# A change to a kernel

A Trainium2 kernel in raw Bass. Each change is traced through the code before it is run; then its result is given, and at the end why.

## The inputs

From the reference program:

~~~python
kernel_name = 'mk_decoder_postln_d1_seqx_r4_e0d5b6'
~~~

The reference program's inputs, by name, type and shape:

~~~text
x: float32 [2, 1024, 256]
ctx_1024: float32 [2, 77, 256]
mask_BxSxS2_ik1: int32 [2, 1024, 77]
L0_attn_Wq: float32 [256, 256]
L0_attn_Wk: float32 [256, 256]
L0_attn_Wv: float32 [256, 256]
L0_xattn_Wq: float32 [256, 256]
L0_xattn_bq: float32 [256]
L0_xattn_Wk: float32 [256, 256]
L0_xattn_bk: float32 [256]
L0_xattn_Wv: float32 [256, 256]
L0_xattn_bv: float32 [256]
L0_xattn_Wo: float32 [256, 256]
L0_xattn_bo: float32 [256]
L0_ffn_Wg: float32 [256, 8]
L0_ffn_bg: float32 [8]
L0_ffn_W1: float32 [8, 256, 512]
L0_ffn_b1: float32 [8, 512]
L0_ffn_W2: float32 [8, 512, 256]
L0_ffn_b2: float32 [8, 256]
L0_ffn_gamma: float32 [256]
L0_ffn_beta: float32 [256]
~~~

## The kernel

This version passes the check below. Parts that the changes do not touch are left out, as marked.

~~~python
from contextlib import ExitStack
import concourse.bass as bass
from concourse import mybir
ALU = mybir.AluOpType
ACT = mybir.ActivationFunctionType
AX_X = mybir.AxisListType.X
F32 = mybir.dt.float32
BF16 = mybir.dt.bfloat16
I32 = mybir.dt.int32
U32 = mybir.dt.uint32
P = 128
B, S, D = 2, 1024, 256
H, HD = 16, 16
SC = 77
NE, F = 8, 512
NT = B * S // P
C2 = D // P
TG = B * S // 512
GH = 4
NG = H // GH
NGRP = B * NG
KT = S // P
UNITS = 2 * NGRP
# ... lines 24 to 26 left out
EPS = 1e-5
# ... lines 28 to 34 left out
VROWS = [min(P, HALF * SC - c * P) for c in range(VC)]
TURNS = [[(h, c) for c in range(VC - 1)] for h in range(2)] + [[(h, VC - 1) for h in range(2)]]
V_RUNS = []
for _h in range(HALF):
    _s = 0
    while _s < SC:
        _r = _h * SC + _s
        _n = min(SC - _s, P - _r % P)
        V_RUNS.append((_h, _s, _n, _r // P, _r % P))
        _s += _n
MAXROW = 96
KROWS = 98
AHEAD = 6
Q_BLOCKS = ((0, 0, 3), (48, 0, 2), (80, 0, 1))
# ... lines 49 to 55 stand in the diff
def build(nc, t):
    with ExitStack() as ctx:
        def sb(name, shape, dt=F32):
            return ctx.enter_context(nc.sbuf_tensor(name, shape, dt))
        def sem(name):
            return ctx.enter_context(nc.semaphore(name))
        bank = [ctx.enter_context(nc.psum_tensor(f"bank{i}", [P, 512], F32)) for i in range(4, 8)]
        quad = ctx.enter_context(nc.psum_tensor("quad", [P, 4, 512], F32))
        bank = [quad[:, i, :] for i in range(4)] + [b[:, :] for b in bank]
        scratch = {w: nc.dram_tensor(f"{w}_parts", (2 * B, 3, HD, 2 * GH * S), BF16, kind="Internal").ap()
                   for w in "qk"}
        ident = sb("ident", [P, P])
        ident16 = sb("ident16", [P, P], BF16)
        block8 = sb("block8", [P, 8])
        iota8 = sb("iota8", [P, NE])
        w_in = {n: sb(n, [P, C2, D]) for n in ("wq", "wk", "wv", "cwq", "cwk", "cwv", "cwo")}
        xres = sb("xres", [P, NT, D])
        attn = sb("attn", [P, 4, 4, 4, GH * HD])
        acc = attn[:, :, :, :, :].rearrange("p a k q c -> p (a k q c)").rearrange("p (n d) -> p n d", d=D)
        stats = sb("stats", [P, NT, 6])
        lnv = sb("lnv", [P, 8, NT])
        ctxT = sb("ctxT", [P, C2, B * SC])
        k2T = sb("k2T", [P, 2, B * SC])
# ... lines 79 to 86 stand in the diff
        wg = sb("wg", [P, C2, NE])
        bg = sb("bg", [P, NE])
# ... lines 89 to 95 stand in the diff
            return first.enter_context(nc.sbuf_tensor(name, shape, dt))
        xT = sb1("xT", [P, C2, B * S])
        parts = sb1("parts", [P, 3, 3, 512], BF16)
        rest = sb1("rest", [P, 2, 512])
        qstack = [sb1(f"qstack{i}", [P, 2, GH, 512], BF16) for i in range(2)]
        kstack = [sb1(f"kstack{i}", [P, GH, S], BF16) for i in range(2)]
# ... lines 102 to 104 left out
        rowmax = sb1("rowmax", [P, 2, 16])
        negparts = sb1("negparts", [P, 2, 32], BF16)
        negrows = sb1("negrows", [32, 2, P], BF16)
        outT = sb1("outT", [P, 512])
        rden = sb1("rden", [P, 16])
# ... lines 110 to 115 stand in the diff
        x1 = sb2("x1", [P, 4, D])
        x1T = sb2("x1T", [P, C2, 512])
        q2T = sb2("q2T", [P, 2, 512])
        sc2 = sb2("sc2", [P, SR, H, SC])
        max2 = sb2("max2", [P, SR, H])
        sum2 = sb2("sum2", [P, SR, H])
        inv2 = sb2("inv2", [P, SR, H])
# ... lines 123 to 142 stand in the diff
        loaded = {n: sem(n) for n in ("w_loaded", "const_loaded", "x_loaded")}
        xT_loaded = [sem(f"xT_loaded{i}") for i in range(TG)]
        qk_ready, hi_done, rest_done, mid_done, parts_done = map(sem, ("qk_ready", "hi_done", "rest_done", "mid_done", "parts_done"))
        parts_stored = [sem(f"parts_stored{i}") for i in range(3)]
        v_ready, v_done, v_zeroed = sem("v_ready"), sem("v_done"), sem("v_zeroed")
        ones_set = sem("ones_set")
        stack_loaded = [sem(f"stack_loaded{i}") for i in range(2)]
        vslot_loaded = [sem(f"vslot_loaded{i}") for i in range(2)]
        max_ready, max_taken = sem("max_ready"), sem("max_taken")
        neg_hi, neg_parts, neg_turned, neg_rows = map(sem, ("neg_hi", "neg_parts", "neg_turned", "neg_rows"))
        neg_loaded = sem("neg_loaded")
        scores_ready, probs_ready, probs_used = map(sem, ("scores_ready", "probs_ready", "probs_used"))
        o_copied, o_turned, o_recip, o_normed = map(sem, ("o_copied", "o_turned", "o_recip", "o_normed"))
        out_stored = sem("out_stored")
        mask_loaded, mask_step, kbd_done = sem("mask_loaded"), sem("mask_step"), sem("kbd_done")
        cross_ready, k2_done, v2_done = sem("cross_ready"), sem("k2_done"), sem("v2_done")
        chain, y1_done, root_wanted, root_done = map(sem, ("chain", "y1_done", "root_wanted", "root_done"))
        x1_done, x1_turned, x1T_done, x1b_done = map(sem, ("x1_done", "x1_turned", "x1T_done", "x1b_done"))
        v2_placed, v2_zeroed = sem("v2_placed"), sem("v2_zeroed")
        q2_ready, q2_done = sem("q2_ready"), sem("q2_done")
        s2_ready, s2_taken, s2_max, s2_shifted, p2_exp = map(sem, ("s2_ready", "s2_taken", "s2_max", "s2_shifted", "p2_exp"))
        s2_summed, s2_recip, p2_done, p2_turned, pT_done = map(sem, ("s2_summed", "s2_recip", "p2_done", "p2_turned", "pT_done"))
# ... lines 165 to 171 stand in the diff
        w_split = sem("w_split")
# ... lines 173 to 178 stand in the diff
        def unit_slot(k):
            return (k // 2) % 2
        @block.sync
        def _(sp):
            sp.dma_start(w_in["wq"][:, :, :], t["wqT"].rearrange("(c p) n -> p c n", p=P)).then_inc(loaded["w_loaded"], 16)
            for g in range(TG):
                sp.dma_start(xT[:, :, g * 512:(g + 1) * 512],
                             t["xT"].rearrange("(c p) n -> p c n", p=P)[:, :, g * 512:(g + 1) * 512]).then_inc(xT_loaded[g], 16)
                if g == 0:
                    for n in ("wk", "wv"):
                        sp.dma_start(w_in[n][:, :, :], t[n + "T"].rearrange("(c p) n -> p c n", p=P)).then_inc(loaded["w_loaded"], 16)
                    sp.dma_start(ident[:, :], t["ident"]).then_inc(loaded["const_loaded"], 16)
            late = [(w_in[n][:, :, :], t[n].rearrange("(c p) n -> p c n", p=P)) for n in ("cwq", "cwk", "cwv", "cwo")]
            late += [(ctxT[:, :, :], t["ctxT"].rearrange("(c p) n -> p c n", p=P)),
                     (block8[:, :], t["block8"]), (iota8[:, :], t["iota8"]),
# ... lines 194 to 200 stand in the diff
                for dst, src in late:
                    sp.dma_start(dst, src).then_inc(loaded["x_loaded"], 16)
            sp.dma_start(maski[:, :, :], t["mask"].rearrange("(n p) s -> p n s", p=P)).then_inc(mask_loaded, 16)
            sp.dma_start(xres[:, :, :], t["x"].rearrange("(n p) d -> p n d", p=P)).then_inc(loaded["x_loaded"], 16)
            def store_parts(n):
                g, job = n // 4, n % 4
                w, half, b = "qk"[job // 2], job % 2, g // 2
                sp.wait_ge(parts_done, n + 1)
                for part in range(3):
                    layout = {"q": "d (h j s) -> h j d s", "k": "d (j h s) -> h j d s"}[w]
                    dst = scratch[w][b * 2 + half, part, :, :].rearrange(layout, h=2, s=512)[g % 2]
                    sp.dma_start(dst, parts[:, n % 3, part, :]).then_inc(parts_stored[n % 3], 16)
            def load_group(pair, slot):
                for row, part, n in Q_BLOCKS:
                    src = scratch["q"][bass.ds(pair, 1), part:part + n, :, :].rearrange("o r d (h g s) -> g (o r d) h s", h=2, g=2)[slot]
                    sp.dma_start(qstack[slot][row:row + n * HD, :, :, :].rearrange("p h j s -> p h (j s)"), src).then_inc(stack_loaded[slot], 16)
                for row, part, n in K_BLOCKS:
                    src = scratch["k"][bass.ds(pair, 1), part:part + n, :, :].rearrange("o r d (g s) -> g (o r d) s", g=2)[slot]
                    sp.dma_start(kstack[slot][row:row + n * HD, :, :].rearrange("p j s -> p (j s)"), src).then_inc(stack_loaded[slot], 16)
# ... lines 220 to 229 left out
            for i in range(3):
                sp.wait_ge(parts_stored[i], 48 * len(range(i, 8, 3)))
            sp.wait_ge(v_done, 4)
# ... lines 233 to 237 left out
            for i in range(3):
                sp.wait_ge(parts_stored[i], 48 * len(range(i, QK_JOBS, 3)))
            sp.wait_ge(v_done, V_JOBS)
            sp.wait_ge(v2_done, 1)
            sp.wait_ge(v2_zeroed, 1)
            for h, s0, n, c, row in V_RUNS:
                sp.dma_start(vbd[row:row + n, :, :, c, h * HD:(h + 1) * HD].rearrange("p b h d -> p (b h) d"),
                             v2[s0:s0 + n, :, :].rearrange("p b (h d) -> p (b h) d", h=2)[:, :, h * HD:(h + 1) * HD]).then_inc(v2_placed, 16)
            def sp_unit(it, k, last):
                u = it * 4 + k
                if not (last and k == 3):
                    load_negmax(u + 2, k + 1)
# ... lines 250 to 266 stand in the diff
            for n in range(NT):
                sp.wait_ge(out_done, n + 1)
                sp.dma_start(out_v[:, n, :], acc[:, n, :]).then_inc(out_stored, 16)
            sp.wait_ge(out_stored, 16 * NT)
        @block.tensor
        def _(pe):
            def project(g, between=lambda: None):
                pe.wait_ge(xT_loaded[g], 16)
                for job in range(4):
                    between()
                    n = 4 * g + job
                    if n == 0:
                        pe.wait_ge(loaded["w_loaded"], 48)
# ... lines 280 to 283 left out
                    for c in range(C2):
                        mm = pe.matmul(bank[QK_BANK[n]], w[:, c, half * P:half * P + P], xT[:, c, g * 512:g * 512 + 512],
                                       start=(c == 0), stop=(c == C2 - 1))
                    mm.then_inc(qk_ready, 1)
                for pair in range(2):
# ... lines 289 to 297 left out
                    for i in range(2):
                        tok = g * 512 + (2 * pair + i) * P
                        for c in range(C2):
                            mm = pe.matmul(bank[V_BANK[m]][:, i * D:(i + 1) * D], xT[:, c, tok:tok + P], w_in["wv"][:, c, :],
                                           start=(c == 0), stop=(c == C2 - 1))
                    mm.then_inc(v_ready, 1)
            def max_pair(u, k, p, halves=(0, 1)):
# ... lines 305 to 308 left out
                for e in halves:
                    mm = pe.matmul(bank[2 * (p % 2) + e], q, kstack[slot][0:MAXROW, j, e * 512:e * 512 + 512],
# ... lines 311 to 320 left out
            def scores(u, k, i):
                slot, half, kt, j = unit_slot(k), k % 2, i // 4, i % 4
                pe.wait_ge(probs_ready, u * STEPS + i + 1)
                mm = pe.matmul(bank[4 + i % 2], kstack[slot][0:KROWS, j, kt * P:kt * P + P],
# ... lines 325 to 336 left out
            for half in range(2):
                for c in range(C2):
                    mm = pe.matmul(bank[6][:, half * B * SC:(half + 1) * B * SC], w_in["cwk"][:, c, half * P:half * P + P], ctxT[:, c, :],
                                   start=(c == 0), stop=(c == C2 - 1))
            mm.then_inc(cross_ready, 1)
            for b in range(B):
                for c in range(C2):
                    mm = pe.matmul(bank[7][0:SC, b * D:(b + 1) * D], ctxT[:, c, b * SC:(b + 1) * SC], w_in["cwv"][:, c, :],
# ... lines 345 to 367 left out
            def unit(it, k, last):
# ... lines 369 to 412 left out
                for qt in range(4):
                    tr = pe.transpose(bank[7][:, qt * P:qt * P + P], outT[:, qt * P:qt * P + P], ident[:, :])
# ... lines 415 to 420 left out
            def turn_x1(g):
# ... lines 422 to 426 left out
                for c in range(C2):
                    for i in range(4):
                        tr = pe.transpose(bank[6 + c][:, i * P:i * P + P], x1[:, i, c * P:c * P + P], ident[:, :])
                    tr.then_inc(x1_turned, 1)
            def project_q2(g, half):
                if half == 0:
                    pe.wait_ge(x1T_done, g * 2 + 2)
                for c in range(C2):
                    mm = pe.matmul(bank[6 + half], w_in["cwq"][:, c, half * P:half * P + P], x1T[:, c, :], start=(c == 0), stop=(c == C2 - 1))
                mm.then_inc(q2_ready, 1)
            def scores2(n, half):
# ... lines 438 to 443 left out
                for e in (2 * half, 2 * half + 1):
                    mm = pe.matmul(bank[e][:, 0:4 * SC], q2T[:, half, i * P:i * P + P],
# ... lines 446 to 449 left out
            def turn_probs(n, between):
                pe.wait_ge(p2_done, n + 1)
                for j, chunks in enumerate(TURNS):
# ... lines 453 to 455 left out
                    for k, (half, c) in enumerate(chunks):
                        flat = sc2[:, n % SR, half * HALF:(half + 1) * HALF, :].rearrange("p h s -> p (h s)")
                        tr = pe.transpose(bank[4 + m % 2][0:VROWS[c], k * P:k * P + P], flat[:, c * P:c * P + VROWS[c]], ident[:, :])
# ... lines 459 to 461 left out
            def values2(g):
# ... lines 463 to 466 left out
                for half in range(2):
                    for c in range(VC):
                        mm = pe.matmul(bank[6 + half], vbd[0:VROWS[c], g // 2, half, c, :], pT[0:VROWS[c], half, c, :],
                                       start=(c == 0), stop=(c == VC - 1))
                    mm.then_inc(o2_ready, 1)
            def project_o2(g):
                pe.wait_ge(o2T_done, g * 2 + 2)
                for i in range(4):
                    for c in range(C2):
                        mm = pe.matmul(bank[6 + i // 2][:, (i % 2) * D:(i % 2 + 1) * D], o2T[:, c, i * P:i * P + P], w_in["cwo"][:, c, :],
# ... lines 477 to 486 left out
            for n in range(NT):
# ... lines 488 to 491 left out
                if i == 1 and g < TG - 1:
                    turn_probs(n, lambda half: project_q2(g + 1, half))
                    for half in range(2):
                        next_scores(half)
                else:
                    turn_probs(n, next_scores)
                if i == 0 and g < TG - 1:
                    turn_x1(g + 1)
# ... lines 500 to 527 stand in the diff
                    pe.wait_ge(w_split, (e * 2 + eo) * 5 + 5)
                (wh, wl), tok = w1[eo], slice(g * 512, g * 512 + 512)
                for fc in range(FC):
                    pe.wait_ge(hid_done, n * FC + fc + 1)
                    terms = [(w, x, c) for c in range(C2) for w, x in ((wh, x2h), (wh, x2l), (wl, x2h))]
                    for k, (w, x, c) in enumerate(terms):
                        mm = pe.matmul(bank[fc], w[:, c, fc * P:fc * P + P], x[:, c, tok], start=(k == 0), stop=(k == len(terms) - 1))
                    mm.then_inc(h_ready, 1)
            def output(e, eo, g):
                n = (e * 2 + eo) * TG + g
                wh, wl = w2[eo]
                pe.wait_ge(hl_done, n * FC + 2 * FC)
                for i in range(4):
                    pe.wait_ge(e_added, n * 4 + i + 1)
                    terms = [(a, w, fc) for fc in range(FC) for a, w in ((hh, wh), (hl, wh), (hh, wl))]
                    for k, (a, w, fc) in enumerate(terms):
                        mm = pe.matmul(bank[4 + i][:, 0:D], a[:, g % 2, fc, i * P:i * P + P], w[:, fc, :], start=(k == 0), stop=(k == len(terms) - 1))
                    mm.then_inc(e_ready, 1)
            def expert_pair(e, last):
                for k in range(2 * TG):
                    if k < 2 * TG - 1:
                        hidden(e, (k + 1) // TG, (k + 1) % TG)
                    elif not last:
# ... lines 551 to 556 stand in the diff
        @block.vector
        def _(dve):
            def split(n):
                hi, mid, low = (parts[:, n % 3, i, :] for i in range(3))
                dve.wait_ge(hi_done, n + 1)
                dve.tensor_tensor(rest[:, n % 2, :], bank[QK_BANK[n]], hi, ALU.subtract).then_inc(rest_done, 1)
# ... lines 563 to 565 left out
                dve.tensor_tensor(low, rest[:, n % 2, :], mid, ALU.subtract).then_inc(parts_done, 1)
# ... lines 567 to 569 left out
            dve.tensor_tensor(v2[:, :, :], bank[7][0:SC, :].rearrange("p (b d) -> p b d", b=B),
                              rows["cbv"][0:SC, :].rearrange("p (o d) -> p o d", o=1).to_broadcast([SC, B, D]), ALU.add).then_inc(v2_done, 1)
# ... lines 572 to 575 left out
            def negate(u, k):
                m, hi, low = rowmax[:, k % 2, :], negparts[:, k % 2, 0:16], negparts[:, k % 2, 16:32]
# ... lines 578 to 591 left out
            links = [0]
# ... lines 593 to 596 left out
            def link(ins):
                dve.wait_ge(chain, mark(ins))
            roots = [0]
            MEAN, VAR, RSTD, T0, T1, ROOT = range(6)
            def moments(lo, hi):
                row = [lnv[:, i, lo:hi] for i in range(8)]
                me, ve, mo, vo = (stats[:, lo:hi, i] for i in (1, 2, 4, 5))
                dve.tensor_tensor(row[T1], ve, vo, ALU.add).then_inc(chain, 1)
                dve.tensor_tensor(row[MEAN], me, mo, ALU.add).then_inc(chain, 1)
                links[0] += 2
                link(dve.tensor_tensor(row[T0], me, mo, ALU.subtract))
                dve.tensor_scalar(row[MEAN], row[MEAN], 0.5, None, ALU.mult).then_inc(chain, 1)
                dve.tensor_tensor(row[T0], row[T0], row[T0], ALU.mult).then_inc(chain, 1)
                links[0] += 2
                link(dve.tensor_scalar(row[T1], row[T1], 1.0 / D, EPS, ALU.mult, ALU.add))
                dve.scalar_tensor_tensor(row[VAR], row[T0], 0.25, row[T1], ALU.mult, ALU.add).then_inc(root_wanted, 1)
                roots[0] += 1
                dve.wait_ge(root_done, roots[0])
                link(dve.tensor_tensor(row[T0], row[ROOT], row[ROOT], ALU.mult))
                link(dve.scalar_tensor_tensor(row[T0], row[T0], -0.5, row[VAR], ALU.mult, ALU.mult))
                link(dve.scalar_tensor_tensor(row[RSTD], row[T0], 1.5, row[ROOT], ALU.add, ALU.mult))
            def add_attention(tiles):
                marks = {}
                for n in list(tiles) + [None]:
# ... lines 621 to 624 left out
                    for m in [m for m in marks if n is None or m < n]:
                        dve.wait_ge(chain, marks.pop(m))
                        bn = dve.bn_stats(stats[:, m, :], xres[:, m, :])
                return bn
            attn_v = attn[:, :, :, :, :].rearrange("p (b g) (f h) q c -> p b h q g f c", b=B, h=2)
            def norm_tile(out, n, src=xres):
                return dve.tensor_scalar(out, src[:, bass.ds(n, 1), :].rearrange("p o d -> p (o d)"),
                                         lnv[:, MEAN, bass.ds(n, 1)], lnv[:, RSTD, bass.ds(n, 1)], ALU.subtract, ALU.mult)
# ... lines 633 to 683 left out
            def residual2(g):
                dve.wait_ge(x1b_done, 4 * g + 4)
                for i in range(5):
# ... lines 687 to 690 left out
                    if i:
                        dve.wait_ge(y2_done, n)
                        bn = dve.bn_stats(stats[:, n - 1, :], xres[:, n - 1, :])
# ... lines 694 to 699 left out
            for n in range(NT):
# ... lines 701 to 705 left out
                if n + FAR < NT:
                    take(n + FAR)
                if n < 4:
                    bn = add_attention(range(KT + 2 * n, KT + 2 * n + 2))
                    if n == 3:
                        link(bn)
                        moments(KT, NT)
                if i == 3 and g < TG - 2:
# ... lines 714 to 766 stand in the diff
                    m = n * FC + fc
                    dve.wait_ge(hid_done, m + FC + 1)
                    if fc == 0:
                        dve.wait_ge(e_ready, n * 4 + (EC - 4))
                    dve.tensor_copy(hh[:, g % 2, fc, :], hid[:, fc, :]).then_inc(hh_done, 1)
                    dve.wait_ge(hh_done, m + 1)
                    dve.tensor_tensor(hl[:, g % 2, fc, :], hid[:, fc, :], hh[:, g % 2, fc, :], ALU.subtract).then_inc(hl_done, 1)
            def add_expert(e, eo, g):
                n = (e * 2 + eo) * TG + g
                for i in range(4):
                    dve.wait_ge(e_ready, n * 4 + (i + 1 + EC))
                    if i == 0:
                        dve.wait_ge(e_added, n * 4 + 4)
                    dve.scalar_tensor_tensor(acc[:, g * 4 + i, :], bank[4 + i][:, 0:D],
                                             gates[:, g * 4 + i, bass.ds(e * 2 + eo, 1)], acc[:, g * 4 + i, :],
                                             ALU.mult, ALU.add).then_inc(e_added, 1)
            def expert_pair(e, last):
                for k in range(2 * TG):
                    if k < 2 * TG - 1:
                        split_hidden(e, (k + 1) // TG, (k + 1) % TG)
# ... lines 787 to 811 stand in the diff
                act.wait_ge(qk_ready, n + 1)
                if n >= 3:
                    act.wait_ge(parts_stored[n % 3], 48 * (n // 3))
                act.activation(parts[:, n % 3, 0, :], bank[QK_BANK[n]], ACT.Copy).then_inc(hi_done, 1)
# ... lines 816 to 876 left out
            def keep_o2(g):
                for half in range(2):
# ... lines 879 to 881 left out
                    act.activation(o2T[:, half, :], bank[6 + half], ACT.Copy).then_inc(o2T_done, 1)
# ... lines 883 to 886 left out
            for n in range(NT):
                g, i = n // 4, n % 4
                keep_turned(n)
                if i == 0 and g < TG - 1:
                    keep_x1T(g + 1)
                if i == 1 and g < TG - 1:
                    keep_q2(g + 1)
                if i == 3:
# ... lines 895 to 907 stand in the diff
                    m = n * FC + fc
                    act.wait_ge(h_ready, m + 1)
                    act.wait_ge(hl_done, m + 1)
                    if g == 0 and fc == 0:
                        act.wait_ge(w_split, (e * 2 + eo) * 5 + 5)
                    act.activation(hid[:, fc, :], bank[fc], ACT.Relu, bias=b1e[:, eo, fc:fc + 1]).then_inc(hid_done, 1)
            with act.Fori(0, NE // 2) as e:
                for eo in range(2):
                    for g in range(TG):
                        relu(e, eo, g)
        @block.gpsimd
        def _(pool):
# ... lines 920 to 927 left out
            pool.wait_ge(max_taken, 2)
            pool.memset(credit[:, 1:2], 0.0).then_inc(probs_ready, 2)
            pool.wait_ge(probs_ready, 2)
            pool.memset(credit[:, 2:3], 0.0).then_inc(probs_used, PR)
# ... lines 932 to 938 stand in the diff
                pool.memset(credit[:, 3:4], 0.0).then_inc(s_, k_)
                pool.wait_ge(s_, k_)
                pool.memset(credit[:, 4:5], 0.0).then_inc(ones_set, 1)
            count = [0]
            def step(ins):
                ins.then_inc(mask_step, 1)
                count[0] += 1
                pool.wait_ge(mask_step, count[0])
            pool.wait_ge(mask_loaded, 16)
            step(pool.memset(one[:, :], 1.0))
            step(pool.memset(power[:, :], -0.5))
            step(pool.memset(vbd[:, :, :, :, :], 0.0))
            pool.memset(credit[:, 5:6], 0.0).then_inc(v2_zeroed, 1)
            step(pool.tensor_scalar(cap[:, :, :], maski[:, :, :], 0.0, -NO_CAP, ALU.is_equal, ALU.mult))
            step(pool.tensor_scalar(cap[:, :, :], cap[:, :, :], NO_CAP, MASKED, ALU.add, ALU.add))
            pool.wait_ge(k2_done, 1)
            for b in range(B):
                for half in range(2):
                    step(pool.tensor_tensor(kbd[:, b, half, :, :],
# ... lines 958 to 963 stand in the diff
            def add_bias2(n):
                pool.wait_ge(x1_done, n // 4 * 4 + 4)
                pool.tensor_tensor(xres[:, n, :], x1[:, n % 4, :], rows["cbo"][:, :], ALU.add).then_inc(x1b_done, 1)
            def over_heads(v):
                return v.rearrange("p (h o) -> p h o", o=1).to_broadcast([P, H, SC])
            def shift(n):
                pool.wait_ge(s2_max, n + 1)
                sc = sc2[:, n % SR, :, :]
                pool.tensor_tensor(sc, sc, over_heads(max2[:, n % SR, :]), ALU.subtract).then_inc(s2_shifted, 1)
            def divide(n):
                pool.wait_ge(s2_recip, n + 1)
                sc = sc2[:, n % SR, :, :]
                pool.tensor_tensor(sc, sc, over_heads(inv2[:, n % SR, :]), ALU.mult).then_inc(p2_done, 1)
# ... lines 977 to 982 left out
            for n in range(NT):
                if n + 1 < NT:
                    divide(n + 1)
                if n + FAR < NT:
                    shift(n + FAR)
                if n == 3:
                    root(2, KT, NT)
# ... lines 990 to 1010 stand in the diff
    from concourse.bass_utils import run_bass_kernel_spmd as run
# ... lines 1012 to 1023 stand in the diff
        "wvT": np.ascontiguousarray(np.asarray(inputs["L0_attn_Wv"]).T),
        "ident": np.eye(P, dtype=np.float32),
        "block8": np.repeat(np.eye(8, dtype=np.float32), HD, axis=0),
        "iota8": np.tile(np.arange(NE, dtype=np.float32), (P, 1)),
    }
    nc = bacc.Bacc("TRN2", target_bir_lowering=False, num_devices=1)
    t = {n: nc.dram_tensor(f"in_{n}", a.shape, mybir.dt.from_np(a.dtype), kind="ExternalInput").ap() for n, a in arrays.items()}
    t["out"] = nc.dram_tensor("out_y", (B * S, D), F32, kind="ExternalOutput").ap()
# ... lines 1032 to 1034 left out
~~~

## The check

Each version is built for the chip and then run in the instruction-level simulator with its race detector on. The run must end, and the outputs must be finite and agree with the reference within bounds. A version can fail by a data race, a semaphore race, a deadlock, NaN or inf, wrong values, a read of memory that it has not written, or a refusal by the build. The simulator fills memory that was never written with NaN and refuses most reads of bytes that still belong to an earlier tile.

## Change 1, to the kernel above

~~~diff
--- before.py
+++ after.py
@@ -49,7 +49,6 @@
 K_BLOCKS = ((0, 0, 1), (16, 0, 1), (32, 0, 1), (48, 1, 1), (64, 1, 1), (80, 2, 1))
 EC = 17
 MASK_STEPS = 9
-GATE_STEPS = 12
 LATE = 17
 LOADS = len(Q_BLOCKS) + len(K_BLOCKS)
 FC = F // P
@@ -79,8 +78,8 @@
         kbd = sb("kbd", [P, B, 2, 8, SC])
         v2 = sb("v2", [SC, B, D])
         vbd = sb("vbd", [P, B, 2, VC, P])
-        maski = sb("maski", [P, NT, SC], I32)
         cap = sb("cap", [P, NT, SC])
+        maski = cap[:, :, :].bitcast(I32)
         power = sb("power", [P, NT])
         rows = {n: sb(f"{n}_row", [P, D]) for n in ("cbv", "cbo", "gamma", "beta")}
         cbq, cbk = sb("cbq", [P, 2]), sb("cbk", [P, 2])
@@ -89,7 +88,7 @@
         b1 = sb("b1", [P, NE, FC])
         one = sb("one", [P, 1])
         b1e = sb("b1e", [P, 2, FC])
-        b2 = sb("b2", [NE, D])
+        b2d = sb("b2d", [P, 4, D])
         credit = sb("credit", [P, 8])
         first = ctx.enter_context(ExitStack())
         def sb1(name, shape, dt=F32):
@@ -110,6 +109,8 @@
         first.close()
         w1raw = sb("w1raw", [P, C2, F])
         w2raw = sb("w2raw", [P, FC, D])
+        w1 = [[sb(f"w1_{i}{j}", [P, C2, F], BF16) for j in "hl"] for i in range(2)]
+        w2 = [[sb(f"w2_{i}{j}", [P, FC, D], BF16) for j in "hl"] for i in range(2)]
         second = ctx.enter_context(ExitStack())
         def sb2(name, shape, dt=F32):
             return second.enter_context(nc.sbuf_tensor(name, shape, dt))
@@ -123,20 +124,17 @@
         pT = sb2("pT", [P, 2, VC, 512])
         o2T = sb2("o2T", [P, 2, 512])
         second.close()
-        x2 = sb("x2", [P, 4, D])
-        x2T = sb("x2T", [P, C2, 512])
+        x2T = sb("x2T", [P, C2, B * S])
         x2h = sb("x2h", [P, C2, B * S], BF16)
         x2l = sb("x2l", [P, C2, B * S], BF16)
-        logits = sb("logits", [P, 4, NE])
-        top = sb("top", [P, 4, 8])
-        topi = sb("topi", [P, 4, 8], U32)
-        topf = sb("topf", [P, 4, 8])
-        gw = sb("gw", [P, 4, 4])
-        pick = sb("pick", [P, 2, 4, NE])
+        logits = sb("logits", [P, NT, NE])
+        top = sb("top", [P, NT, 8])
+        topi = sb("topi", [P, NT, 8], U32)
+        topf = sb("topf", [P, NT, 8])
+        gw = sb("gw", [P, NT, 4])
+        pick = sb("pick", [P, 2, NT, NE])
         gates = sb("gates", [P, NT, NE])
-        gT = sb("gT", [NE, 4, P])
-        w1 = [[sb(f"w1_{i}{j}", [P, C2, F], BF16) for j in "hl"] for i in range(2)]
-        w2 = [[sb(f"w2_{i}{j}", [P, FC, D], BF16) for j in "hl"] for i in range(2)]
+        gT = sb("gT", [P, P])
         hid = sb("hid", [P, 4, 512])
         hh = sb("hh", [P, 2, FC, 512], BF16)
         hl = sb("hl", [P, 2, FC, 512], BF16)
@@ -165,7 +163,8 @@
         o2_ready, o2T_done = sem("o2_ready"), sem("o2T_done")
         y2_ready, y2_done = sem("y2_ready"), sem("y2_done")
         x2_done, x2_turned, x2T_done, x2h_done, x2l_done = map(sem, ("x2_done", "x2_turned", "x2T_done", "x2h_done", "x2l_done"))
-        logits_ready, gate_step, gap_done, gap_exp = map(sem, ("logits_ready", "gate_step", "gap_done", "gap_exp"))
+        logits_ready, gap_done, gap_exp, stat_done, mom_done = map(sem, ("logits_ready", "gap_done", "gap_exp", "stat_done", "mom_done"))
+        pool_chain, xb_done = sem("pool_chain"), sem("xb_done")
         gates_done, gates_turned, gT_done, bias_ready, acc_set = map(sem, ("gates_done", "gates_turned", "gT_done", "bias_ready", "acc_set"))
         w_fetched = [sem("w1_fetched"), sem("w2_fetched")]
         out_done = sem("out_done")
@@ -173,6 +172,8 @@
         h_ready, hid_done, hh_done, hl_done = map(sem, ("h_ready", "hid_done", "hh_done", "hl_done"))
         e_ready, e_added = sem("e_ready"), sem("e_added")
         block = ctx.enter_context(nc.Block())
+        ORDER = [(0, 0), (0, 1), (1, 0), (0, 2), (1, 1), (0, 3), (1, 2), (1, 3)]
+        MOMENTS = [o for o in ORDER if o[1] < TG - 1]
         QK_JOBS, V_JOBS = 4 * TG, 2 * TG
         QK_BANK = [4 + n % 2 for n in range(QK_JOBS)]
         V_BANK = [6 + m % 2 for m in range(V_JOBS)]
@@ -194,7 +195,7 @@
                      (cbq[:, :], t["cbq"].rearrange("(h p) -> p h", p=P)), (cbk[:, :], t["cbk"].rearrange("(h p) -> p h", p=P)),
                      (wg[:, :, :], t["wg"].rearrange("(c p) n -> p c n", p=P)),
                      (bg[:, :], t["bg"].rearrange("(o n) -> o n", o=1).to_broadcast([P, NE])),
-                     (b1[:, :, :], t["b1"].rearrange("e (c p) -> p e c", p=P)), (b2[:, :], t["b2"])]
+                     (b1[:, :, :], t["b1"].rearrange("e (c p) -> p e c", p=P)), (b2d[:, :, :], t["b2d"])]
             late += [(rows[n][:, :], t[n].rearrange("(o n) -> o n", o=1).to_broadcast([P, D])) for n in ("cbv", "cbo", "gamma", "beta")]
             assert len(late) == LATE
             with nc.allow_non_contiguous_dma(reason="small bias vectors go over the partitions"):
@@ -250,17 +251,19 @@
                 if k % 2 == 1 and not last:
                     sp.wait_ge(probs_used, u * STEPS + (STEPS + PR))
                     load_group(it + 1, unit_slot(k))
+            def fetch_expert(e):
+                sp.dma_start(w1raw[:, :, :], t["w1"][bass.ds(e, 1), :, :].rearrange("o (c p) f -> p (o c) f", p=P)).then_inc(w_fetched[0], 16)
+                sp.dma_start(w2raw[:, :, :], t["w2"][bass.ds(e, 1), :, :].rearrange("o (c p) f -> p (o c) f", p=P)).then_inc(w_fetched[1], 16)
+            fetch_expert(0)
             with sp.Fori(0, 3) as it:
                 for k in range(4):
                     sp_unit(it, k, False)
             for k in range(4):
                 sp_unit(3, k, True)
-            def fetch_expert(e):
-                sp.dma_start(w1raw[:, :, :], t["w1"][bass.ds(e, 1), :, :].rearrange("o (c p) f -> p (o c) f", p=P)).then_inc(w_fetched[0], 16)
-                sp.dma_start(w2raw[:, :, :], t["w2"][bass.ds(e, 1), :, :].rearrange("o (c p) f -> p (o c) f", p=P)).then_inc(w_fetched[1], 16)
-            sp.wait_ge(o_normed, UNITS + 1)
-            fetch_expert(0)
-            with sp.Fori(1, NE) as e:
+            for e in range(1, 3):
+                sp.wait_ge(w_split, e * 5)
+                fetch_expert(e)
+            with sp.Fori(3, NE) as e:
                 sp.wait_ge(w_split, e * 5)
                 fetch_expert(e)
             out_v = t["out"].rearrange("(n p) d -> p n d", p=P)
@@ -500,28 +503,20 @@
                 if i == 3:
                     values2(g)
                     project_o2(g)
+            pe.wait_ge(s2_taken, NT)
             pe.wait_ge(y2_done, NT)
-            with pe.Fori(0, TG) as g:
+            for m in range(C2 * TG):
+                g, c = m // C2, m % C2
                 pe.wait_ge(x2_done, g * 4 + 4)
+                for i in range(4):
+                    tr = pe.transpose(bank[m][:, i * P:i * P + P], xres[:, 4 * g + i, c * P:c * P + P], ident[:, :])
+                tr.then_inc(x2_turned, 1)
+            pe.wait_ge(x2T_done, 2 * TG)
+            pe.wait_ge(x2l_done, 2 * TG)
+            for n in range(NT):
                 for c in range(C2):
-                    for i in range(4):
-                        tr = pe.transpose(bank[4 + c][:, i * P:i * P + P], x2[:, i, c * P:c * P + P], ident[:, :])
-                    tr.then_inc(x2_turned, 1)
-                pe.wait_ge(x2T_done, g * 2 + 2)
-                for i in range(4):
-                    for c in range(C2):
-                        mm = pe.matmul(bank[6][:, i * NE:(i + 1) * NE], x2T[:, c, i * P:i * P + P], wg[:, c, :], start=(c == 0), stop=(c == C2 - 1))
-                mm.then_inc(logits_ready, 1)
-                pe.wait_ge(gates_done, g + 1)
-                for i in range(4):
-                    tr = pe.transpose(bank[7][0:NE, i * P:i * P + P], pick[:, 0, i, :], ident[:, :])
-                tr.then_inc(gates_turned, 1)
-                pe.wait_ge(gT_done, g + 1)
-                for i in range(4):
-                    mm = pe.matmul(bank[i // 2][:, (i % 2) * D:(i % 2 + 1) * D], gT[:, i, :], b2[:, :], start=True, stop=True)
-                mm.then_inc(bias_ready, 1)
-                pe.wait_ge(acc_set, g * 4 + 4)
-                pe.wait_ge(x2l_done, g * 2 + 2)
+                    mm = pe.matmul(bank[4][:, n * NE:(n + 1) * NE], x2T[:, c, n * P:n * P + P], wg[:, c, :], start=(c == 0), stop=(c == C2 - 1))
+            mm.then_inc(logits_ready, 1)
             def hidden(e, eo, g):
                 n = (e * 2 + eo) * TG + g
                 if g == 0:
@@ -551,6 +546,17 @@
                         hidden(e + 1, 0, 0)
                     output(e, k // TG, k % TG)
             hidden(0, 0, 0)
+            pe.wait_ge(gates_done, 1)
+            pe.transpose(bank[5][:, 0:P], gates[:, :, :].rearrange("p n e -> p (n e)"), ident[:, :]).then_inc(gates_turned, 1)
+            pe.wait_ge(gT_done, 1)
+            for n in range(NT):
+                q, row = n // 2, n // 4 * 32
+                if n % 2 == 0 and q >= 4:
+                    pe.wait_ge(acc_set, q - 3)
+                mm = pe.matmul(bank[4 + q % 4][:, (n % 2) * D:(n % 2 + 1) * D], gT[row:row + 32, :], b2d[row:row + 32, n % 4, :], start=True, stop=True)
+                if n % 2:
+                    mm.then_inc(bias_ready, 1)
+            pe.wait_ge(acc_set, NT // 2)
             with pe.Fori(0, NE // 2 - 1) as e:
                 expert_pair(e, False)
             expert_pair(NE // 2 - 1, True)
@@ -714,53 +720,42 @@
                     norm_x1(g + 2)
             link(residual2(TG - 1))
             moments(0, NT)
-            with dve.Fori(0, TG) as g:
-                dve.wait_ge(x2_turned, g * 2 + 1)
-                for i in range(4):
-                    norm_tile(x2[:, i, :], g * 4 + i).then_inc(x2_done, 1)
+            def low_x2(g):
                 for c in range(C2):
                     dve.wait_ge(x2h_done, g * 2 + c + 1)
-                    dve.tensor_tensor(x2l[:, c, bass.ds(g * 512, 512)], bank[4 + c], x2h[:, c, bass.ds(g * 512, 512)],
+                    dve.tensor_tensor(x2l[:, c, g * 512:g * 512 + 512], bank[2 * g + c], x2h[:, c, g * 512:g * 512 + 512],
                                       ALU.subtract).then_inc(x2l_done, 1)
-                steps = [0]
-                def step(ins):
-                    ins.then_inc(gate_step, 1)
-                    steps[0] += 1
-                    dve.wait_ge(gate_step, g * GATE_STEPS + steps[0])
-                dve.wait_ge(logits_ready, g + 1)
-                step(dve.tensor_tensor(logits[:, :, :], bank[6][:, 0:4 * NE].rearrange("p (i e) -> p i e", e=NE),
-                                       bg[:, :].rearrange("p (o e) -> p o e", o=1).to_broadcast([P, 4, NE]), ALU.add))
-                for i in range(4):
-                    norm_tile(xres[:, bass.ds(g * 4 + i, 1), :].rearrange("p o d -> p (o d)"), g * 4 + i)
-                for i in range(4):
-                    mx = dve.max(top[:, i, :], logits[:, i, :])
-                step(mx)
-                dve.tensor_tensor(gw[:, :, 0], top[:, :, 1], top[:, :, 0], ALU.subtract).then_inc(gap_done, 1)
-                for i in range(4):
-                    mx = dve.max_index(topi[:, i, :], top[:, i, :], logits[:, i, :])
-                step(mx)
-                step(dve.tensor_copy(topf[:, :, :], topi[:, :, :]))
-                for j in range(2):
-                    step(dve.tensor_tensor(pick[:, j, :, :], iota8[:, :].rearrange("p (o e) -> p o e", o=1).to_broadcast([P, 4, NE]),
-                                           topf[:, :, j:j + 1].to_broadcast([P, 4, NE]), ALU.is_equal))
-                dve.wait_ge(gap_exp, g + 1)
-                step(dve.tensor_scalar(gw[:, :, 3], gw[:, :, 1], 1.0, None, ALU.add))
-                step(dve.reciprocal(gw[:, :, 2], gw[:, :, 3]))
-                step(dve.tensor_tensor(gw[:, :, 3], gw[:, :, 1], gw[:, :, 2], ALU.mult))
-                for j in range(2):
-                    step(dve.tensor_tensor(pick[:, j, :, :], pick[:, j, :, :], gw[:, :, 2 + j:3 + j].to_broadcast([P, 4, NE]), ALU.mult))
-                step(dve.tensor_tensor(pick[:, 0, :, :], pick[:, 0, :, :], pick[:, 1, :, :], ALU.add))
-                dve.tensor_copy(gates[:, bass.ds(g * 4, 4), :], pick[:, 0, :, :]).then_inc(gates_done, 1)
-                dve.wait_ge(gates_turned, g + 1)
-                dve.tensor_copy(gT[:, :, :].rearrange("p i t -> p (i t)"), bank[7][0:NE, :]).then_inc(gT_done, 1)
-                dve.wait_ge(bias_ready, g + 1)
-                for i in range(4):
-                    dve.tensor_tensor(acc[:, bass.ds(g * 4 + i, 1), :].rearrange("p o d -> p (o d)"),
-                                      bank[i // 2][:, (i % 2) * D:(i % 2 + 1) * D],
-                                      xres[:, bass.ds(g * 4 + i, 1), :].rearrange("p o d -> p (o d)"), ALU.add).then_inc(acc_set, 1)
-                assert steps[0] == GATE_STEPS
-            dve.wait_ge(gates_done, TG)
-            dve.wait_ge(acc_set, NT)
+            for g in range(TG):
+                for n in range(4 * g, 4 * g + 4):
+                    dve.tensor_scalar(xres[:, n, :], xres[:, n, :], lnv[:, MEAN, n:n + 1], lnv[:, RSTD, n:n + 1],
+                                      ALU.subtract, ALU.mult).then_inc(x2_done, 1)
+                if g:
+                    low_x2(g - 1)
+            low_x2(TG - 1)
+            dve.wait_ge(logits_ready, 1)
+            link(dve.tensor_tensor(logits[:, :, :], bank[4][:, 0:NT * NE].rearrange("p (n e) -> p n e", e=NE),
+                                   bg[:, :].rearrange("p (o e) -> p o e", o=1).to_broadcast([P, NT, NE]), ALU.add))
+            for n in range(NT):
+                mx = dve.max(top[:, n, :], logits[:, n, :])
+            link(mx)
+            dve.tensor_tensor(gw[:, :, 0], top[:, :, 1], top[:, :, 0], ALU.subtract).then_inc(gap_done, 1)
+            for n in range(NT):
+                mx = dve.max_index(topi[:, n, :], top[:, n, :], logits[:, n, :])
+            link(mx)
+            link(dve.tensor_copy(topf[:, :, :], topi[:, :, :]))
+            for j in range(2):
+                eq = dve.tensor_tensor(pick[:, j, :, :], iota8[:, :].rearrange("p (o e) -> p o e", o=1).to_broadcast([P, NT, NE]),
+                                       topf[:, :, j:j + 1].to_broadcast([P, NT, NE]), ALU.is_equal)
+            dve.wait_ge(gap_exp, 1)
+            link(dve.tensor_scalar(gw[:, :, 3], gw[:, :, 1], 1.0, None, ALU.add))
+            link(dve.reciprocal(gw[:, :, 2], gw[:, :, 3]))
+            link(dve.tensor_tensor(gw[:, :, 3], gw[:, :, 1], gw[:, :, 2], ALU.mult))
+            for j in range(2):
+                pk = dve.tensor_tensor(pick[:, j, :, :], pick[:, j, :, :], gw[:, :, 2 + j:3 + j].to_broadcast([P, NT, NE]), ALU.mult)
+            link(pk)
+            dve.tensor_tensor(gates[:, :, :], pick[:, 0, :, :], pick[:, 1, :, :], ALU.add).then_inc(gates_done, 1)
+            dve.wait_ge(gates_turned, 1)
+            dve.tensor_copy(gT[:, :], bank[5][:, 0:P]).then_inc(gT_done, 1)
             def split_hidden(e, eo, g):
                 n = (e * 2 + eo) * TG + g
                 for fc in range(FC):
@@ -787,25 +782,55 @@
                     elif not last:
                         split_hidden(e + 1, 0, 0)
                     add_expert(e, k // TG, k % TG)
+                    if last and k >= TG:
+                        finish(k - TG)
+            def group_stats(g):
+                for n in range(4 * g, 4 * g + 4):
+                    bn = dve.bn_stats(stats[:, n, :], acc[:, n, :])
+                    bn.then_inc(stat_done, 1)
+                return bn
+            def await_moments(k, g):
+                if g < TG - 1:
+                    dve.wait_ge(mom_done, MOMENTS.index((k, g)) + 1)
+                else:
+                    dve.wait_ge(stat_done, 4 * ORDER.index((k, g)) + 4)
+                    moments(4 * g, 4 * g + 4)
+            def first_norm(g):
+                await_moments(0, g)
+                if g == 0:
+                    dve.wait_ge(xb_done, 1)
+                tiles = range(4 * g, 4 * g + 4)
+                for n in tiles:
+                    ins = dve.scalar_tensor_tensor(acc[:, n, :], acc[:, n, :], lnv[:, MEAN, n:n + 1], rows["gamma"][:, :], ALU.subtract, ALU.mult)
+                link(ins)
+                for n in tiles:
+                    ins = dve.scalar_tensor_tensor(acc[:, n, :], acc[:, n, :], lnv[:, RSTD, n:n + 1], xres[:, n, :], ALU.mult, ALU.add)
+                link(ins)
+                group_stats(g)
+            def last_norm(g):
+                await_moments(1, g)
+                for n in range(4 * g, 4 * g + 4):
+                    dve.tensor_scalar(acc[:, n, :], acc[:, n, :], lnv[:, MEAN, n:n + 1], lnv[:, RSTD, n:n + 1],
+                                      ALU.subtract, ALU.mult).then_inc(out_done, 1)
+            def finish(g):
+                dve.wait_ge(e_added, 4 * (NE - 1) * TG + 4 * g + 8)
+                group_stats(g)
+                if g:
+                    first_norm(g - 1)
+                if g > 1:
+                    last_norm(g - 2)
+            for q in range(NT // 2):
+                dve.wait_ge(bias_ready, q + 1)
+                dve.tensor_tensor(acc[:, 2 * q:2 * q + 2, :], bank[4 + q % 4].rearrange("p (n d) -> p n d", d=D),
+                                  xres[:, 2 * q:2 * q + 2, :], ALU.add).then_inc(acc_set, 1)
             split_hidden(0, 0, 0)
+            dve.wait_ge(acc_set, NT // 2)
             with dve.Fori(0, NE // 2 - 1) as e:
                 expert_pair(e, False)
             expert_pair(NE // 2 - 1, True)
-            dve.wait_ge(e_added, 4 * NE * TG + 4)
-            for n in range(NT):
-                bn = dve.bn_stats(stats[:, n, :], acc[:, n, :])
-            link(bn)
-            moments(0, NT)
-            for n in range(NT):
-                link(dve.tensor_scalar(acc[:, n, :], acc[:, n, :], lnv[:, MEAN, n:n + 1], lnv[:, RSTD, n:n + 1], ALU.subtract, ALU.mult))
-                link(dve.tensor_tensor(acc[:, n, :], acc[:, n, :], rows["gamma"][:, :], ALU.mult))
-                link(dve.tensor_tensor(acc[:, n, :], acc[:, n, :], rows["beta"][:, :], ALU.add))
-                link(dve.tensor_tensor(acc[:, n, :], acc[:, n, :], xres[:, n, :], ALU.add))
-                link(dve.bn_stats(stats[:, n, :], acc[:, n, :]))
-            moments(0, NT)
-            for n in range(NT):
-                dve.tensor_scalar(acc[:, n, :], acc[:, n, :], lnv[:, MEAN, n:n + 1], lnv[:, RSTD, n:n + 1],
-                                  ALU.subtract, ALU.mult).then_inc(out_done, 1)
+            first_norm(TG - 1)
+            for g in range(TG - 2, TG):
+                last_norm(g)
         @block.scalar
         def _(act):
             def high(n):
@@ -895,13 +920,13 @@
                     keep_o2(g)
                 if n + FAR - 1 < NT:
                     exp2(n + FAR - 1)
-            with act.Fori(0, TG) as g:
-                for c in range(C2):
-                    act.wait_ge(x2_turned, g * 2 + c + 2)
-                    act.activation(x2T[:, c, :], bank[4 + c], ACT.Copy).then_inc(x2T_done, 1)
-                    act.activation(x2h[:, c, bass.ds(g * 512, 512)], bank[4 + c], ACT.Copy).then_inc(x2h_done, 1)
-                act.wait_ge(gap_done, g + 1)
-                act.activation(gw[:, :, 1], gw[:, :, 0], ACT.Exp).then_inc(gap_exp, 1)
+            for m in range(C2 * TG):
+                g, c = m // C2, m % C2
+                act.wait_ge(x2_turned, m + 1)
+                act.activation(x2T[:, c, g * 512:g * 512 + 512], bank[m], ACT.Copy).then_inc(x2T_done, 1)
+                act.activation(x2h[:, c, g * 512:g * 512 + 512], bank[m], ACT.Copy).then_inc(x2h_done, 1)
+            act.wait_ge(gap_done, 1)
+            act.activation(gw[:, :, 1], gw[:, :, 0], ACT.Exp).then_inc(gap_exp, 1)
             def relu(e, eo, g):
                 n = (e * 2 + eo) * TG + g
                 for fc in range(FC):
@@ -932,7 +957,7 @@
             pool.wait_ge(probs_used, PR)
             pool.wait_ge(loaded["const_loaded"], 16)
             pool.tensor_copy(ident16[:, :], ident[:, :]).then_inc(ones_set, 1)
-            for i, (s_, k_) in enumerate(((o_copied, 1), (o_turned, 1), (o_normed, 1), (x2_turned, 1),
+            for i, (s_, k_) in enumerate(((o_copied, 1), (o_turned, 1), (o_normed, 1),
                            (hid_done, FC),
                            (e_added, 4), (e_ready, EC), (hl_done, FC))):
                 pool.wait_ge(ones_set, 3 + i)
@@ -958,6 +983,18 @@
                                             k2T[:, half, b * SC:(b + 1) * SC].rearrange("p (o s) -> p o s", o=1).to_broadcast([P, 8, SC]),
                                             block8[:, :].rearrange("p (h o) -> p h o", o=1).to_broadcast([P, 8, SC]), ALU.mult))
             assert count[0] == MASK_STEPS
+            def split_weights(e, eo):
+                m = e * 2 + eo
+                pool.wait_ge(e_ready, m * 16 + (EC - 16))
+                for k, (raw, w) in enumerate(((w1raw, w1), (w2raw, w2))):
+                    pool.wait_ge(w_fetched[k], m * 16 + 16)
+                    pool.tensor_tensor(w[eo][0][:, :, :], raw[:, :, :], one[:, :].rearrange("p (a b) -> p a b", a=1).to_broadcast(list(raw.shape)), ALU.mult).then_inc(w_split, 1)
+                    if k == 0:
+                        pool.tensor_copy(b1e[:, eo, :].rearrange("p (o c) -> p o c", o=1), b1[:, bass.ds(m, 1), :]).then_inc(w_split, 1)
+                    pool.wait_ge(w_split, m * 5 + (2, 4)[k])
+                    pool.tensor_tensor(w[eo][1][:, :, :], raw[:, :, :], w[eo][0][:, :, :], ALU.subtract).then_inc(w_split, 1)
+            pool.wait_ge(loaded["x_loaded"], 16 * (LATE + 1))
+            split_weights(0, 0)
             def root(k, lo, hi):
                 pool.wait_ge(root_wanted, k)
                 pool.tensor_tensor(lnv[:, 5, lo:hi], lnv[:, 1, lo:hi], power[:, lo:hi], ALU.pow).then_inc(root_done, 1)
@@ -990,21 +1027,41 @@
                 if n + 4 < NT:
                     add_bias2(n + 4)
             root(3, 0, NT)
-            def split_weights(e, eo):
-                m = e * 2 + eo
-                pool.wait_ge(e_ready, m * 16 + (EC - 16))
-                for k, (raw, w) in enumerate(((w1raw, w1), (w2raw, w2))):
-                    pool.wait_ge(w_fetched[k], m * 16 + 16)
-                    pool.tensor_tensor(w[eo][0][:, :, :], raw[:, :, :], one[:, :].rearrange("p (a b) -> p a b", a=1).to_broadcast(list(raw.shape)), ALU.mult).then_inc(w_split, 1)
-                    if k == 0:
-                        pool.tensor_copy(b1e[:, eo, :].rearrange("p (o c) -> p o c", o=1), b1[:, bass.ds(m, 1), :]).then_inc(w_split, 1)
-                    pool.wait_ge(w_split, m * 5 + (2, 4)[k])
-                    pool.tensor_tensor(w[eo][1][:, :, :], raw[:, :, :], w[eo][0][:, :, :], ALU.subtract).then_inc(w_split, 1)
-            with pool.Fori(0, NE // 2) as e:
+            split_weights(0, 1)
+            pool.wait_ge(acc_set, NT // 2)
+            pool.tensor_tensor(xres[:, :, :], xres[:, :, :], rows["beta"][:, :].rearrange("p (o d) -> p o d", o=1).to_broadcast([P, NT, D]),
+                               ALU.add).then_inc(xb_done, 1)
+            with pool.Fori(1, NE // 2) as e:
                 for eo in range(2):
                     split_weights(e, eo)
-            root(4, 0, NT)
-            root(5, 0, NT)
+            links = [0]
+            def link(ins):
+                ins.then_inc(pool_chain, 1)
+                links[0] += 1
+                pool.wait_ge(pool_chain, links[0])
+            def moments(k, g):
+                lo, hi = 4 * g, 4 * g + 4
+                mean, var, rstd, a, b, root_ = (lnv[:, i, lo:hi] for i in range(6))
+                me, ve, mo, vo = (stats[:, lo:hi, i] for i in (1, 2, 4, 5))
+                pool.wait_ge(stat_done, 4 * ORDER.index((k, g)) + 4)
+                link(pool.tensor_tensor(mean, me, mo, ALU.add))
+                link(pool.tensor_tensor(a, me, mo, ALU.subtract))
+                link(pool.tensor_tensor(b, ve, vo, ALU.add))
+                link(pool.tensor_scalar(mean, mean, 0.5, None, ALU.mult))
+                link(pool.tensor_tensor(a, a, a, ALU.mult))
+                link(pool.tensor_scalar(b, b, 1.0 / D, EPS, ALU.mult, ALU.add))
+                link(pool.tensor_scalar(a, a, 0.25, None, ALU.mult))
+                link(pool.tensor_tensor(var, a, b, ALU.add))
+                link(pool.tensor_tensor(root_, var, power[:, lo:hi], ALU.pow))
+                link(pool.tensor_tensor(a, root_, root_, ALU.mult))
+                link(pool.tensor_tensor(a, a, var, ALU.mult))
+                link(pool.tensor_scalar(a, a, -0.5, 1.5, ALU.mult, ALU.add))
+                pool.tensor_tensor(rstd, a, root_, ALU.mult).then_inc(mom_done, 1)
+            for k, g in MOMENTS:
+                if (k, g) == (1, TG - 2):
+                    root(4, NT - 4, NT)
+                moments(k, g)
+            root(5, NT - 4, NT)
 def kernel(**inputs):
     import numpy as np
     import concourse.bacc as bacc
@@ -1012,12 +1069,15 @@
     x = np.ascontiguousarray(inputs["x"]).reshape(B * S, D)
     def a(name):
         return np.ascontiguousarray(inputs[name])
+    b2d = np.zeros((P, 4, D), np.float32)
+    for n in range(NT):
+        b2d[n * NE:(n + 1) * NE, n % 4] = a("L0_ffn_b2")
     arrays = {
         "ctxT": np.ascontiguousarray(a("ctx_1024").reshape(B * SC, D).T), "mask": a("mask_BxSxS2_ik1").reshape(B * S, SC),
         "cwq": a("L0_xattn_Wq"), "cwk": a("L0_xattn_Wk"), "cwv": a("L0_xattn_Wv"), "cwo": a("L0_xattn_Wo"),
         "cbq": a("L0_xattn_bq"), "cbk": a("L0_xattn_bk"), "cbv": a("L0_xattn_bv"), "cbo": a("L0_xattn_bo"),
         "wg": a("L0_ffn_Wg"), "bg": a("L0_ffn_bg"), "w1": a("L0_ffn_W1"), "b1": a("L0_ffn_b1"),
-        "w2": a("L0_ffn_W2"), "b2": a("L0_ffn_b2"), "gamma": a("L0_ffn_gamma"), "beta": a("L0_ffn_beta"),
+        "w2": a("L0_ffn_W2"), "b2d": b2d, "gamma": a("L0_ffn_gamma"), "beta": a("L0_ffn_beta"),
         "x": x, "xT": np.ascontiguousarray(x.T),
         "wqT": np.ascontiguousarray(np.asarray(inputs["L0_attn_Wq"]).T),
         "wkT": np.ascontiguousarray(np.asarray(inputs["L0_attn_Wk"]).T),
~~~

### Trace

1. Hunks in order:
 - `GATE_STEPS` goes.
 - `maski` becomes an I32 view of `cap`.
 - `b2` becomes `b2d` [P,4,D].
 - `w1`, `w2` move ahead of the `sb2` stack.
 - `x2` goes. `x2T`, the gate tiles and `gT` change size.
 - Semaphores `gate_step` out; `stat_done`, `mom_done`, `pool_chain`, `xb_done` in; `ORDER`, `MOMENTS` added.
 - SP fetches expert 0 before the attention units and peels e=1,2.
 - PE unrolls the x2 transposes over banks 0..7, logits in bank 4, gate transpose in bank 5, bias matmuls in banks 4..7.
 - DVE normalizes `xres` in place, has one gate pass, and a pipelined tail.
 - ACT unrolls its copies; the `x2_turned` credit goes.
 - Pool splits expert 0 early, adds beta, and computes most moments.
 - The host builds `b2d`.

2. Mask view. The DMA writes `maski`; Pool waits `mask_loaded` 16, then `cap` is written from the same bytes, 4 bytes to 4 bytes, each element at its own address. Nothing printed reads the integers afterwards. The next step waits on `mask_step`. Closed.

3. Does `w1raw` land on live bytes now that `o_normed` is no longer awaited? After `first.close()` the stack restarts at `xT`. `xT` is 2·2048·4 = 16384 bytes, `parts` 9216, `rest` 4096, then `qstack0`. `w1raw` 4096 and `w2raw` 4096 cover 0..8191; `w1` covers 8192..16383; `w2` covers 16384..24575. All lie on `xT` and `parts`. Before `fetch_expert(0)` SP has waited every `parts_stored` count and `v_done` 8. The stored parts imply all q/k matmuls have read `xT`; `v_done` implies the v matmuls have. Pool's split follows `w_fetched`, so it inherits this order.

4. The shifted `sb2` buffers. `x1` now spans 24576..28671 (`parts` tail and `rest`), `x1T` 28672..32767 (end of `rest`, start of `qstack0`), `q2T` more of `qstack0`, `sc2` further stacks. `x1T` is written by ACT after `x1_turned` from PE. PE matmuls finish in program order, as the Trainium skill's TensorE page states, so earlier stack reads are finished if the turn comes after the last unit. Lines 477 to 486, which place `turn_x1(0)`, are left out; the definitions stand after `unit`. No printed line shows an early turn.

5. Third stack over second. `x2T` (16384 bytes) covers `x1`, `x1T`, `q2T` and the start of `sc2`. ACT writes it after `x2_turned`; PE waited `s2_taken` NT and `y2_done` NT first. Pool's read of `x1` reaches PE through `x1b_done` and `y2_done`; Pool's `sc2` work through `p2_done`. Ordered.

6. Expert counters. `split_weights(0,0)` waits `e_ready` 1, against the credit of 17, and `x_loaded` 16·18; LATE stays 17 plus `xres`. `w_split` reaches 5. SP at e=1 waits 5, at e=2 waits 10, and split (0,1) waits `e_ready` 17. Split (1,0) waits 33, met by 17+16 outputs. Does Pool block attention? Its wait needs SP's fetch, which needs `v2_zeroed`, already issued by Pool, and work by PE, DVE and ACT. No cycle appears.

7. x2 pass. DVE increments `x2_done` for four tiles, PE waits g·4+4 and fills banks 2g, 2g+1. ACT waits m+1; without the old credit this is right for m=0 (1), 3 (4), 7 (8). DVE reads the bank only after `x2h_done`, which follows both ACT copies, so ACT and DVE never share a bank. PE then waits `x2l_done` 8 before reusing banks 4 and 0..3. The credit chain's `3 + i` still steps by one with seven entries.

8. Gates. Logits fill 128 columns of bank 4, each group closed before the next start. `gates_done` goes to PE, the transpose fills bank 5, DVE waits `gates_turned`; that also orders DVE's later scalar reads of `gates`, replacing the removed `gates_done` wait. The unlinked `pick` equalities precede several linked DVE operations, so their results are complete before the multiplication.

9. Bias. For n=0 rows 0..31, n=5 rows 32..63 with column block 1, n=15 rows 96..127 with block 3. `b2d` holds b2 at rows n·8..n·8+7 in block n%4, zeros elsewhere, so only tile n's experts count. Both operands start at 0/32/64/96, which the TensorE page allows. That page's memory companion on PSUM warns against different row tiles in one bank: row 0 uses banks 4,5; row 32 banks 6,7; row 64 returns to 4,5 only after `acc_set` 1 and 2, each after a DVE read of finished matmuls. Safe. `hidden(0,0,0)` uses banks 0..3 and credited `hid_done`, so PE reaches the bias without DVE's expert loop.

10. Tail order. finish(0): stats (0,0). finish(1): (0,1), then first_norm(0) gives (1,0). finish(2): (0,2), (1,1). finish(3): (0,3), (1,2). After the loop: (1,3). This equals `ORDER`. The `e_added` wait: credit 4 + 4·(28+g) + 4 = 4·7·4+4g+8, equal to the code.

11. Could `root(4)` deadlock? Pool takes (0,0),(0,1),(1,0),(0,2),(1,1), then `root(4)`, then (1,2), then `root(5)`. DVE's fourth root request comes from first_norm(3), after last_norm(1) consumed (1,1), five moments. It then waits `root_done` 4, which Pool is serving. last_norm(2) waits `mom_done` 6, then last_norm(3) requests root 5. No cycle.

12. Shared statistics. DVE rewrites `stats` for (1,g) after `mom_done` for (0,g); Pool's reads are linked before that. Pool rewrites `lnv` after `stat_done` of (1,g), issued after linked norm reads. Columns 12..15 belong to DVE and `root`. The Pool formula equals DVE's, Newton step included.

13. Beta. Pool adds it to `xres` after `acc_set` 8, the last DVE read of the plain value; PE's transposes finished long before. first_norm(0) waits `xb_done`. The result is (acc−mean)·gamma·rstd + beta + x2, as before. `out_done` rises in tile order.

14. Space. `maski` (4928 bytes) and `x2` (4096) go; `x2T` adds 12288 and `b2d` 3072. Only a partial total can be formed, and growth is moderate.

15. No fault found. The riskiest access is the early write of `w1raw`, `w1` and `w2` over `xT` and `parts`, closed by the `parts_stored` and `v_done, V_JOBS` waits. The residual risk is the placement of phase two over the stacks, in left-out lines. The forecast is a pass.

Verdict before the run: it passes the check (chance of passing: 82 in 100).

### Result

The version passed the check.

## Why change 1 passed

A near version failed with a data race:

~~~text
PsumBankConflict: PSUM bank conflict (core 0): DVE READ(quad) and the earlier Activation READ(quad) both use PSUM bank 4, partitions 0-31, and nothing orders them: the earlier instruction is Activation instruction #652 and engine DVE is only synchronized with Activation instructions through #651.
Prior Instruction I-7448 : ACT Activation out=[dt.float32@x2T_set:[[4096, 128], [1, 512]]] in=[dt.float32@quad_set:[[2048, 128], [1, 512]], 0, 1, 0] func=ActivationFunctionType.Copy  update:S[x2T_done]++1
[cut]
~~~

From that version to this one:

~~~diff
--- before.py
+++ after.py
@@ -924,6 +924,6 @@
                 g, c = m // C2, m % C2
                 act.wait_ge(x2_turned, m + 1)
+                act.activation(x2T[:, c, g * 512:g * 512 + 512], bank[m], ACT.Copy).then_inc(x2T_done, 1)
                 act.activation(x2h[:, c, g * 512:g * 512 + 512], bank[m], ACT.Copy).then_inc(x2h_done, 1)
-                act.activation(x2T[:, c, g * 512:g * 512 + 512], bank[m], ACT.Copy).then_inc(x2T_done, 1)
             act.wait_ge(gap_done, 1)
             act.activation(gw[:, :, 1], gw[:, :, 0], ACT.Exp).then_inc(gap_exp, 1)
~~~

The version holds because DVE's only wait before reading `bank[2 * g + c]` in `low_x2`, `dve.wait_ge(x2h_done, g * 2 + c + 1)`, covers both ACT reads of that bank. ACT copies `x2T` first and increments `x2h_done` on the second copy. The PSUM page says the ScalarE queue is strict FIFO, so when `x2h_done` arrives the `x2T` copy in front of it is finished too.

The near version swaps the two `act.activation` lines. Then `x2h_done` rises after the first copy, while the `x2T` copy of the same bank may still run. The message names the pair: a DVE read, and instruction #652 writing `x2T` and incrementing `x2T_done`, with DVE "only synchronized with Activation instructions through #651". Number 651 is likely the `x2h` copy. DVE waits for `x2h_done` and never for `x2T_done`.

The rule is the PSUM page's, and the message applies it: two engines on one bank and quadrant collide even when both only read, and different bytes do not help. On a chip that page reports `PSUM_COLLISION` (not run here). The removed ACT loop had the same `x2T`, `x2h` order, which protected the kernel before the change.

The trace in hindsight. The forecast was right. Step 7 decided it: `x2h_done`, "which follows both ACT copies", is exactly what the swap takes away. Recounted and matching: the byte ranges of steps 3 to 5, the `e_added` target 120+4g of step 10, and the five moments of step 11.

Step 15 named the early write of `w1raw` as riskiest; the run with the near fault points to the copy order instead. Step 4 rested on left-out lines for the place of the first `turn_x1`, and step 14 on a partial space total. The pass settles both for the build and the simulator, not for the chip.

To carry over. When two reads of one PSUM bank on one engine are followed by another engine's read behind a single semaphore, check that the increment sits on the later of the two; reads against reads collide as well.
